# A change to a kernel

A Trainium2 kernel in Tile for eight cores. Each change is traced through the code before it is run; then its result is given, and at the end why.

## The inputs

From the reference program:

~~~python
kernel_name = 'mk_vit_tower_d1_tok_img768_r4_baa32f'
~~~

The reference program's inputs, by name, type and shape, before any split over the cores:

~~~text
x: bfloat16 [128, 3, 64, 64]
L0_tok_W: bfloat16 [192, 768]
L0_tok_b: bfloat16 [192]
L0_attn_W_attn: bfloat16 [192, 576]
L0_attn_b_attn: bfloat16 [576]
L0_attn_W_proj: bfloat16 [192, 192]
L0_attn_b_proj: bfloat16 [192]
L0_ffn_norm_scale: bfloat16 [192]
L0_ffn_gate_w: bfloat16 [16, 192]
L0_ffn_gate_b: bfloat16 [16]
L0_ffn_mlp1_w: bfloat16 [16, 768, 192]
L0_ffn_mlp1_b: bfloat16 [16, 768]
L0_ffn_mlp2_w: bfloat16 [16, 192, 384]
L0_ffn_mlp2_b: bfloat16 [16, 192]
~~~

## The kernel

This version passes the check below. Lines that stand in the diff are not repeated here, as marked.

~~~python
import math
import numpy as np
import ml_dtypes
from concourse import mybir
ACT = mybir.ActivationFunctionType
ALU = mybir.AluOpType
F32 = mybir.dt.float32
BF = mybir.dt.bfloat16
AX = mybir.AxisListType
# ... lines 10 to 16 stand in the diff
    return {
        "x": (ranks, None, None, None),
        "L0_ffn_mlp1_w": (ranks, None, None),
        "L0_ffn_mlp2_w": (ranks, None, None),
# ... lines 21 to 27 stand in the diff
    parts["bd"] = sel
    qm = np.zeros((128, 96), np.float32)
    for p in range(96):
        qm[p, (p // 16) * 16:(p // 16) * 16 + 16] = 1.0
    parts["qm"] = qm
    cl = np.zeros((128, 96), np.float32)
    cr = np.zeros((128, 16), np.float32)
    for j in range(16):
        cl[j, j::16] = 1.0
        cr[j, j + 1:] = -1e30
    parts["cl"] = cl
    parts["cr"] = cr
    inv = 1.0 / 10000.0 ** (np.arange(0, HD, 2, dtype=np.float32) / HD)
    fr = np.arange(T, dtype=np.float32)[:, None] * inv[None, :]
    sin = np.repeat(np.sin(fr), 2, axis=-1)
    sin[:, 0::2] *= -1.0
    st = np.zeros((128, 2, 16), np.float32)
    for p in range(96):
        st[p, 0] = sin[:, p % 16] * 0.25
        st[p, 1] = sin[:, p % 16]
    parts["sin"] = st.reshape(128, 32)
    offs, cols, o = {}, [], 0
    for k, v in parts.items():
        offs[k] = (o, o + v.shape[1])
        o += v.shape[1]
        cols.append(v)
    cos = _cos_table().view(np.uint16)
    offs["cos"] = (o, o + cos.shape[1])
    return offs, np.concatenate([np.concatenate(cols, axis=1).astype(ml_dtypes.bfloat16).view(np.uint16), cos], axis=1)
def _cos_table():
    inv = 1.0 / 10000.0 ** (np.arange(0, HD, 2, dtype=np.float32) / HD)
    fr = np.arange(T, dtype=np.float32)[:, None] * inv[None, :]
    cos = np.repeat(np.cos(fr), 2, axis=-1)
    ct = np.zeros((128, 2, 16), np.float32)
    for p in range(96):
        ct[p, 0] = cos[:, p % 16] * 0.25
        ct[p, 1] = cos[:, p % 16]
    return ct.reshape(128, 32).astype(np.float32)
def kernel(tc, ins, outs):
    nc = tc.nc
# ... lines 68 to 74 stand in the diff
        tc.sbuf_pool(name="moe", bufs=4) as mp,
        tc.psum_pool(name="ps", bufs=1) as pp,
    ):
        def bank(tag, shape, dt=F32):
            return pp.tile(shape, dt, name="ps_" + tag, tag=tag)
        x_sb = [cp.tile([64, 3, 512], BF, name=f"x_sb{u}") for u in range(2)]
# ... lines 81 to 127 stand in the diff
        nc.vector.memset(eps1[:], EPS)
        eps2 = cp.tile([128, 1], F32, name="eps2")
        nc.vector.memset(eps2[:], EPS * EPS)
        xnT, yT, tT, vaug = [], [], [], []
# ... lines 132 to 138 stand in the diff
            vaug.append(v_)
        pat = [cp.tile([128, 6, 128], BF, name=f"pat{u}") for u in range(2)]
        xr = [cp.tile([64, 3, 4, 128], BF, name=f"xr{u}") for u in range(2)]
# ... lines 142 to 185 stand in the diff
            r = ap.tile([128, 1], F32, name=f"r{nm}{u}")
            nc.scalar.activation(r[:], lv[:], ACT.Exp, scale=-0.5)
            return r
        def layer_stats(h, nm, u):
            st = ap.tile([128, 6], F32, name=f"st{nm}{u}")
            nc.vector.bn_stats(st[:], h[:])
# ... lines 192 to 201 stand in the diff
            xn = ap.tile([128, 192], BF, name=f"xn{u}")
# ... lines 203 to 287 stand in the diff
                n = rows[k]
                nc.tensor.matmul(gp[:], tT[u][0:n, k, :], gT[0:n, k, :], start=(k == 0), stop=(k == 1))
            m8 = ap.tile([128, 8], F32, name=f"m8{u}")
            nc.vector.max(m8[:], gp[:])
            nm = ap.tile([128, 1], F32, name=f"nm{u}")
            nc.vector.tensor_scalar(nm[:], m8[:, 0:1], -1.0, None, op0=ALU.mult)
            eg = ap.tile([128, 16], F32, name=f"eg{u}")
            nc.scalar.activation(eg[:], gp[:], ACT.Exp, bias=nm[:])
            em = ap.tile([128, 16], F32, name=f"em{u}")
            es = ap.tile([128, 1], F32, name=f"es{u}")
            nc.vector.scalar_tensor_tensor(em[:], gp[:], m8[:, 3:4], eg[:], op0=ALU.is_ge, op1=ALU.mult, accum_out=es[:])
            er = ap.tile([128, 1], F32, name=f"er{u}")
            nc.vector.reciprocal(er[:], es[:])
# ... lines 301 to 397 stand in the diff
~~~

## The check

Each version is built for the chip and then run in the instruction-level simulator with its race detector on. The run must end, and the outputs must be finite and agree with the reference within bounds. A version can fail by a data race, a semaphore race, a deadlock, NaN or inf, wrong values, a read of memory that it has not written, or a refusal by the build. The simulator fills memory that was never written with NaN and refuses most reads of bytes that still belong to an earlier tile. Tile gives a tile its slot at its first write; tiles of one tag take their slots in the order in which the code first writes them, while other ready work may be reordered; a deadlock over slots is found when the kernel is built. The race detector takes semaphore waits and drains, with what follows from them, as order. Queue order serves between TensorE's matmuls and transposes, except in the row-tile case below; on another engine it does not order a compute instruction's write after an earlier compute instruction's read, whatever the distance. It also counts as data races, when nothing orders them, two engines on one PSUM bank and 32-partition quadrant, reads included; two matmuls from different row tiles of one tiling mode into one bank and quadrant; and two Pool instructions in which different Q7 cores both read or both write the same 16 partitions, the cores being counted from each operand's start partition. A wait on an engine's compute instruction covers its earlier compute instructions. Most reads of SBUF or PSUM bytes last written under another tensor's name are refused, padding included.

## Change 1, to the kernel above

~~~diff
--- before.py
+++ after.py
@@ -10,7 +10,7 @@
 NH, HD, T, C, E = 12, 16, 16, 192, 16
 EPS = 1e-5
 ALPHA = 1.702
-SOLO = 4
+SOLO = 5
 GLU_CAP = ALPHA * 7.0 / (1.0 + math.exp(-ALPHA * 7.0))
 def input_shard_spec():
     ranks = ("core_a", "core_b", "hbm")
@@ -21,7 +21,6 @@
     }
 def _bf16_constants():
     parts = {}
-    parts["ident"] = np.eye(128, dtype=np.float32)
     sel = np.zeros((128, 128), np.float32)
     for p in range(128):
         sel[p, (p // 16) * 16:(p // 16) * 16 + 16] = 1.0
@@ -68,7 +67,8 @@
     out = outs[0]
     offs, cb = _bf16_constants()
     cb_d = nc.inline_tensor(cb, name="cb")
-    one_d = nc.inline_tensor(np.tile(np.array([0.0, 1.0], np.float32), 8 * 384).reshape(1, 8, 768).astype(ml_dtypes.bfloat16), name="oned")
+    id_d = nc.inline_tensor(np.eye(128, dtype=np.float32).astype(ml_dtypes.bfloat16), name="idd")
+    one_d = nc.inline_tensor(np.tile(np.repeat(np.array([0.0, 1.0], np.float32), 128), 48).reshape(1, 48, 256).astype(ml_dtypes.bfloat16), name="oned")
     with (
         tc.sbuf_pool(name="const", bufs=1) as cp,
         tc.sbuf_pool(name="act", bufs=1) as ap,
@@ -81,47 +81,53 @@
         xd = ins["x"][:, :, :, :].rearrange("b c h w -> c b (h w)")
         cbt = cp.tile([128, cb.shape[1]], mybir.dt.uint16, name="cbt")
         wk = cp.tile([96, 2, 768], BF, name="wk")
-        def load_x(u):
-            for c in range(3):
-                nc.sync.dma_start(out=x_sb[u][:, c, :], in_=xd[c, 8 * u:8 * u + 8].rearrange("b (y f) -> b y f", y=8))
-        nc.sync.dma_start(out=wk[:], in_=ins["L0_tok_W"][:, :].rearrange("(k p) f -> p k f", p=96))
-        nc.scalar.dma_start(out=cbt[:], in_=cb_d[:, :])
-        load_x(0)
-        K = {k: cbt[:, a:b].bitcast(F32 if k == "cos" else BF) for k, (a, b) in offs.items()}
-        ident = K["ident"]
-        cos = K["cos"].rearrange("p (a t) -> p a t", a=2)
-        row = lambda name: ins[name][:].rearrange("(a c) -> a c", a=1)
+        ident = cp.tile([128, 128], BF, name="ident")
         tokb = cp.tile([1, 192], BF, name="tokb")
-        nc.scalar.dma_start(out=tokb[:], in_=row("L0_tok_b"))
         w1n = cp.tile([128, 2, 6, 192], BF, name="w1n")
         w2n = cp.tile([96, 2, 2, 384], BF, name="w2n")
         wat = cp.tile([97, 2, 576], BF, name="wat")
-        load_x(1)
-        nc.sync.dma_start(out=w1n[:, 0], in_=ins["L0_ffn_mlp1_w"][0].rearrange("(t p) h -> p t h", p=128))
-        nc.scalar.dma_start(out=wat[0:96], in_=ins["L0_attn_W_attn"][:, :].rearrange("(k p) f -> p k f", p=96))
-        nc.sync.dma_start(out=wat[96:97, 1, :], in_=row("L0_attn_b_attn"))
-        nc.sync.dma_start(out=w2n[:], in_=ins["L0_ffn_mlp2_w"][:, :, :].rearrange("j (k p) i -> p j k i", p=96))
-        nc.sync.dma_start(out=w1n[:, 1], in_=ins["L0_ffn_mlp1_w"][1].rearrange("(t p) h -> p t h", p=128))
-        nc.scalar.preload_act_table_set("natural_log_exp_and_others")
         wpr = cp.tile([97, 2, 192], BF, name="wpr")
         gwn = cp.tile([16, 192], BF, name="gwn")
         nsr = cp.tile([1, 192], BF, name="nsr")
         gT = cp.tile([97, 2, 16], BF, name="gT")
-        W1 = [cp.tile([97, 8, 2 * 768], BF, name=f"W1_{j}") for j in range(2)]
-        W2 = [cp.tile([128, 8, 3 * 192], BF, name=f"W2_{j}") for j in range(2)]
+        b1n = cp.tile([16, 768], BF, name="b1n")
+        b1p = cp.tile([16, 768], BF, name="b1p")
         b2 = cp.tile([16, 192], BF, name="b2")
-        nc.sync.dma_start(out=wpr[0:96], in_=ins["L0_attn_W_proj"][:, :].rearrange("(k p) f -> p k f", p=96))
-        nc.sync.dma_start(out=wpr[96:97, 1, :], in_=row("L0_attn_b_proj"))
-        nc.sync.dma_start(out=gwn[:], in_=ins["L0_ffn_gate_w"][:, :])
-        nc.sync.dma_start(out=nsr[:], in_=row("L0_ffn_norm_scale"))
-        nc.sync.dma_start(out=gT[96:97, 1, :], in_=row("L0_ffn_gate_b"))
-        nc.sync.dma_start(out=b2[:], in_=ins["L0_ffn_mlp2_b"][:, :])
-        for j in range(2):
-            nc.sync.dma_start(
-                out=W1[j][96:97, :, 768:1536],
-                in_=ins["L0_ffn_mlp1_b"][:, :].rearrange("(r j) c -> j r c", j=2)[j:j + 1],
-            )
-            nc.sync.dma_start(out=W1[j][96:97, :, 0:768], in_=one_d[:, :, :])
+        W1 = cp.tile([97, 6, 8, 512], BF, name="W1")
+        W2 = cp.tile([128, 6, 8, 192], BF, name="W2")
+        row = lambda name: ins[name][:].rearrange("(a c) -> a c", a=1)
+        def load_x(eng, u, c):
+            eng.dma_start(out=x_sb[u][:, c, :], in_=xd[c, 8 * u:8 * u + 8].rearrange("b (y f) -> b y f", y=8))
+        sp, aq = nc.sync, nc.scalar
+        wkd = ins["L0_tok_W"][:, :].rearrange("(k p) f -> p k f", p=96)
+        load_x(sp, 0, 0)
+        aq.dma_start(out=ident[:], in_=id_d[:, :])
+        sp.dma_start(out=wk[:, 0], in_=wkd[:, 0])
+        aq.dma_start(out=wk[:, 1], in_=wkd[:, 1])
+        load_x(sp, 0, 1)
+        load_x(aq, 0, 2)
+        aq.dma_start(out=tokb[:], in_=row("L0_tok_b"))
+        sp.dma_start(out=wat[0:96], in_=ins["L0_attn_W_attn"][:, :].rearrange("(k p) f -> p k f", p=96))
+        aq.dma_start(out=w1n[:, 0], in_=ins["L0_ffn_mlp1_w"][0].rearrange("(p t) h -> p t h", p=128))
+        sp.dma_start(out=wat[96:97, 1, :], in_=row("L0_attn_b_attn"))
+        sp.dma_start(out=w2n[:], in_=ins["L0_ffn_mlp2_w"][:, :, :].rearrange("j (k p) i -> p j k i", p=96))
+        sp.dma_start(out=w1n[:, 1], in_=ins["L0_ffn_mlp1_w"][1].rearrange("(p t) h -> p t h", p=128))
+        aq.dma_start(out=cbt[:], in_=cb_d[:, :])
+        nc.scalar.preload_act_table_set("natural_log_exp_and_others")
+        for c in range(3):
+            load_x(sp, 1, c)
+        sp.dma_start(out=gwn[:], in_=ins["L0_ffn_gate_w"][:, :])
+        sp.dma_start(out=nsr[:], in_=row("L0_ffn_norm_scale"))
+        sp.dma_start(out=wpr[0:96], in_=ins["L0_attn_W_proj"][:, :].rearrange("(k p) f -> p k f", p=96))
+        sp.dma_start(out=wpr[96:97, 1, :], in_=row("L0_attn_b_proj"))
+        sp.dma_start(out=b1n[:], in_=ins["L0_ffn_mlp1_b"][:, :])
+        sp.dma_start(out=gT[96:97, 1, :], in_=row("L0_ffn_gate_b"))
+        sp.dma_start(out=b2[:], in_=ins["L0_ffn_mlp2_b"][:, :])
+        W1r = W1[:].rearrange("p c r (k f) -> p c r k f", k=2)
+        sp.dma_start(out=W1r[96:97, :, :, 0, :].rearrange("p c r f -> p (c r) f"), in_=one_d[:, :, :])
+        K = {k: cbt[:, a:b].bitcast(F32 if k == "cos" else BF) for k, (a, b) in offs.items()}
+        cosT = K["cos"].rearrange("p (a t) -> p a t", a=2)
+        sinT = K["sin"].rearrange("p (a t) -> p a t", a=2)
         ones = cp.tile([1, 128], BF, name="ones")
         nc.vector.memset(ones[:], 1.0)
         eps1 = cp.tile([128, 1], F32, name="eps1")
@@ -132,7 +138,7 @@
         for u in range(2):
             for lst, nm in ((xnT, "xnT"), (yT, "yT"), (tT, "tT")):
                 t_ = cp.tile([97, 2, 128], BF, name=f"{nm}{u}")
-                nc.gpsimd.memset(t_[96:97, :, :], 1.0)
+                nc.vector.memset(t_[96:97, :, :], 1.0)
                 lst.append(t_)
             v_ = cp.tile([128, NH, 17], BF, name=f"vaug{u}")
             nc.gpsimd.memset(v_[:, :, 16:17], 1.0)
@@ -142,44 +148,49 @@
         wkT = cp.tile([128, 6, 192], BF, name="wkT")
         acc = [None, None]
         wv = wk[:].rearrange("p k (s f c) -> p k s f c", s=2, c=3)
-        def tok_weights():
-            for hf in range(2):
-                ps = bank(("A1", "B1")[hf], [128, 3, 192], BF)
-                for m in range(3):
-                    c, s = divmod(3 * hf + m, 2)
-                    for k in range(2):
-                        nc.tensor.transpose(ps[:, m, k * 96:(k + 1) * 96], wv[:, k, s, :, c], ident[0:96, 0:96])
-                nc.vector.tensor_copy(wkT[:, 3 * hf:3 * hf + 3, :], ps[:])
+        def tok_weights(c):
+            ps = bank(("A1", "B1", "T1")[c], [128, 2, 192], BF)
+            for s in range(2):
+                for k in range(2):
+                    nc.tensor.transpose(ps[:, s, k * 96:(k + 1) * 96], wv[:, k, s, :, c], ident[0:96, 0:96])
+            eng = nc.vector.tensor_copy if c == 1 else nc.scalar.copy
+            eng(out=wkT[:, 2 * c:2 * c + 2, :], in_=ps[:])
+        def reorder(u, c, eng):
+            xv = x_sb[u][:].rearrange("p c (r w q) -> p c w r q", r=8, w=4, q=16)
+            eng.tensor_copy(out=xr[u][:, c].rearrange("p w (r q) -> p w r q", q=16), in_=xv[:, c])
+        def patches(u, c):
+            ps = bank((f"T{u}", f"A{u}", f"B{u}")[c], [128, 4, 64], BF)
+            for w in range(4):
+                nc.tensor.transpose(ps[:, w, :], xr[u][:, c, w, :], ident[0:64, 0:64])
+            src = ps[:].rearrange("p w (b s) -> p s b w", s=2)
+            dst = pat[u][:, 2 * c:2 * c + 2, :].rearrange("p s (b w) -> p s b w", w=4)
+            if c == 1:
+                nc.scalar.copy(out=dst, in_=src)
+            else:
+                nc.vector.tensor_copy(out=dst, in_=src)
         def embed(u):
-            xv = x_sb[u][:].rearrange("p c (r w q) -> p c w r q", r=8, w=4, q=16)
             h = bank(f"acc{u}", [128, 192])
-            for c in range(3):
-                nc.vector.tensor_copy(xr[u][:, c].rearrange("p w (r q) -> p w r q", q=16), xv[:, c])
-            for c in range(3):
-                ps = bank((f"T{u}", f"A{u}", f"B{u}")[c], [128, 4, 64], BF)
-                for w in range(4):
-                    nc.tensor.transpose(ps[:, w, :], xr[u][:, c, w, :], ident[0:64, 0:64])
-                src = ps[:].rearrange("p w (b s) -> p s b w", s=2)
-                dst = pat[u][:, 2 * c:2 * c + 2, :].rearrange("p s (b w) -> p s b w", w=4)
-                if c != 1:
-                    nc.scalar.copy(out=dst, in_=src)
-                else:
-                    nc.vector.tensor_copy(dst, src)
             nc.tensor.matmul(h[:], ones[:], tokb[:], start=True, stop=False)
             for ch in range(6):
                 nc.tensor.matmul(h[:], pat[u][:, ch, :], wkT[:, ch, :], start=False, stop=(ch == 5))
             acc[u] = h
         wrot = cp.tile([97, 2, 384], BF, name="wrot")
-        rv = wrot[:].rearrange("p k (i g) -> p k i g", g=2)
-        av = wat[:, :, 0:384].rearrange("p k (i g) -> p k i g", g=2)
-        for g in range(2):
-            nc.gpsimd.tensor_copy(rv[0:96, :, :, g], av[0:96, :, :, 1 - g])
-            nc.gpsimd.tensor_copy(rv[96:97, 1, :, g], av[96:97, 1, :, 1 - g])
         nsc = cp.tile([96, 2], F32, name="nsc")
-        m1 = [cp.tile([96, 2, 768], BF, name=f"m1_{j}") for j in range(2)]
-        m2 = [cp.tile([128, 3, 192], BF, name=f"m2_{j}") for j in range(2)]
+        m1 = cp.tile([96, 6, 512], BF, name="m1")
+        m2 = cp.tile([128, 6, 192], BF, name="m2")
         og = [cp.tile([64, 8, 384], BF, name=f"og{u}") for u in range(2)]
         rows = (96, 97)
+        def rotated():
+            rv = wrot[:].rearrange("p k (i g) -> p k i g", g=2)
+            av = wat[:, :, 0:384].rearrange("p k (i g) -> p k i g", g=2)
+            for g in range(2):
+                nc.gpsimd.tensor_copy(rv[0:96, :, :, g], av[0:96, :, :, 1 - g])
+                nc.gpsimd.tensor_copy(rv[96:97, 1, :, g], av[96:97, 1, :, 1 - g])
+        def bias_rows():
+            nc.gpsimd.tensor_copy(b1p[:].rearrange("e (t p) -> e t p", t=6), b1n[:].rearrange("e (p t) -> e t p", t=6))
+            for pc in range(6):
+                j, a = divmod(pc, 3)
+                nc.sync.dma_start(out=W1r[96:97, pc, :, 1, :], in_=b1p[j:16:2, a * 256:(a + 1) * 256])
         def rsq(var, scale, eps, nm, u):
             lv = ap.tile([128, 1], F32, name=f"lv{nm}{u}")
             nc.scalar.activation(lv[:], var, ACT.Ln, scale=scale, bias=eps[:])
@@ -192,10 +203,11 @@
             mv = ap.tile([128, 2], F32, name=f"mv{nm}{u}")
             nc.vector.bn_aggr(mv[:], st[:])
             return mv
-        combT, xn2s = [None, None], [None, None]
+        xn2s, bcs = [None, None], [None, None]
+        order = [2 * r + j for j in range(2) for r in range(8)]
         def phase_a(u):
             A, B, Tb = f"A{u}", f"B{u}", f"T{u}"
-            embed(u)
+            AB = (A, B)
             h = acc[u]
             mv = layer_stats(h, "a", u)
             rstd = rsq(mv[:, 1:2], 1.0, eps1, "a", u)
@@ -203,85 +215,90 @@
             nc.vector.tensor_scalar(xn[:], h[:], mv[:, 0:1], rstd[:], op0=ALU.subtract, op1=ALU.mult)
             ps = bank(Tb, [96, 2, 128], BF)
             for k in range(2):
-                nc.tensor.transpose(ps[:, k, :], xn[:, k * 96:(k + 1) * 96], ident)
+                nc.tensor.transpose(ps[:, k, :], xn[:, k * 96:(k + 1) * 96], ident[:])
             nc.vector.tensor_copy(xnT[u][0:96], ps[:])
             X = xnT[u]
-            rt = bank(A, [96, 2, 2, 128])
-            qk = bank(B, [96, 2, 2, 128])
-            for dst, wsrc in ((rt, wrot), (qk, wat)):
-                for a in range(2):
-                    for g in range(2):
+            pq = []
+            for g in range(2):
+                p_ = bank(AB[g], [96, 2, 2, 128])
+                for i_, wsrc in ((0, wrot), (1, wat)):
+                    for a in range(2):
                         o = a * 192 + g * 96
                         for k in range(2):
                             n = rows[k]
-                            nc.tensor.matmul(dst[:, a, g, :], wsrc[0:n, k, o:o + 96], X[0:n, k, :], start=(k == 0), stop=(k == 1))
+                            nc.tensor.matmul(p_[:, i_, a, :], wsrc[0:n, k, o:o + 96], X[0:n, k, :], start=(k == 0), stop=(k == 1))
+                pq.append(p_)
             vp = bank(Tb, [128, 192])
             for k in range(2):
                 n = rows[k]
                 nc.tensor.matmul(vp[:], X[0:n, k, :], wat[0:n, k, 384:576], start=(k == 0), stop=(k == 1))
-            rb = ap.tile([96, 2, 2, 128], BF, name=f"rb{u}")
-            nc.scalar.copy(out=rb[:], in_=rt[:])
-            qc = ap.tile([96, 2, 2, 128], BF, name=f"qc{u}")
-            g4 = lambda t_: t_.rearrange("p a g (b t) -> p a (g b) t", t=16)
-            nc.vector.tensor_tensor(g4(qc[:]), g4(qk[:]), cos[0:96].unsqueeze(2).broadcast_to([96, 2, 16, 16]), op=ALU.mult)
-            sin = K["sin"][0:96].rearrange("p (a t) -> p a t", a=2)
-            nc.vector.tensor_tensor(g4(rb[:]), g4(rb[:]), sin.unsqueeze(2).broadcast_to([96, 2, 16, 16]), op=ALU.mult)
-            nc.vector.tensor_tensor(qc[:], qc[:], rb[:], op=ALU.add)
+            t4 = lambda t_: t_.rearrange("p a (b t) -> p a b t", t=16)
+            qcs, qxs, scs, prs = [], [], [], []
+            rbs = []
+            for g in range(2):
+                rb = ap.tile([96, 2, 128], BF, name=f"rb{u}{g}")
+                nc.scalar.copy(out=rb[:], in_=pq[g][:, 0])
+                rbs.append(rb)
             nc.scalar.copy(out=vaug[u][:, :, 0:16], in_=vp[:].rearrange("p (h d) -> p h d", d=16))
-            qx = ap.tile([96, 16, 6, 16], BF, name=f"qx{u}")
-            nc.vector.tensor_tensor(
-                qx[:],
-                qc[:, 0].rearrange("p g (b t) -> p (g b) t", t=16).unsqueeze(2).broadcast_to([96, 16, 6, 16]),
-                K["qm"][0:96].rearrange("p (h t) -> p h t", t=16).unsqueeze(1).broadcast_to([96, 16, 6, 16]),
-                op=ALU.mult,
-            )
-            sc = bank(A, [96, 16, 16])
-            nc.tensor.matmul(sc[:], K["cl"][0:16, :], K["cr"][0:16].unsqueeze(1).broadcast_to([16, 16, 16]), start=True, stop=False, skip_group_check=True)
             for g in range(2):
+                qc = ap.tile([96, 2, 128], BF, name=f"qc{u}{g}")
+                tab = lambda t_: t_[0:96].unsqueeze(2).broadcast_to([96, 2, 8, 16])
+                nc.vector.tensor_tensor(t4(qc[:]), t4(pq[g][:, 1]), tab(cosT), op=ALU.mult)
+                nc.vector.tensor_tensor(t4(rbs[g][:]), t4(rbs[g][:]), tab(sinT), op=ALU.mult)
+                nc.vector.tensor_tensor(qc[:], qc[:], rbs[g][:], op=ALU.add)
+                qcs.append(qc)
+                qx = ap.tile([96, 8, 6, 16], BF, name=f"qx{u}{g}")
+                nc.vector.tensor_tensor(
+                    qx[:],
+                    qc[:, 0].rearrange("p (b t) -> p b t", t=16).unsqueeze(2).broadcast_to([96, 8, 6, 16]),
+                    K["qm"][0:96].rearrange("p (h t) -> p h t", t=16).unsqueeze(1).broadcast_to([96, 8, 6, 16]),
+                    op=ALU.mult,
+                )
+                sc = bank(AB[g], [96, 8, 16])
+                nc.tensor.matmul(sc[:], K["cl"][0:16, :], K["cr"][0:16].unsqueeze(1).broadcast_to([16, 8, 16]), start=True, stop=False, skip_group_check=True)
                 for b in range(8):
-                    i = g * 8 + b
                     nc.tensor.matmul(
-                        sc[:, i, :], qx[:, i].rearrange("p h t -> p (h t)"), qc[:, 1, g, b * 16:(b + 1) * 16],
-                        start=False, stop=(i == 15), skip_group_check=True)
-            mx = ap.tile([96, 16], F32, name=f"mx{u}")
-            nc.vector.tensor_reduce(mx[:], sc[:], axis=AX.X, op=ALU.max)
-            sd = ap.tile([96, 16, 16], F32, name=f"sd{u}")
-            nc.vector.tensor_tensor(sd[:], sc[:], mx[:].unsqueeze(2).broadcast_to([96, 16, 16]), op=ALU.subtract)
-            pr = ap.tile([96, 2, 128], BF, name=f"pr{u}")
-            nc.scalar.activation(pr[:].rearrange("p g c -> p (g c)"), sd[:].rearrange("p a b -> p (a b)"), ACT.Exp)
-            pT = bank(Tb, [128, 2, 96], BF)
+                        sc[:, b, :], qx[:, b].rearrange("p h t -> p (h t)"), qc[:, 1, b * 16:(b + 1) * 16],
+                        start=False, stop=(b == 7), skip_group_check=True)
+                scs.append(sc)
+            yn = ap.tile([128, 12, 16], BF, name=f"yn{u}")
             for g in range(2):
-                nc.tensor.transpose(pT[:, g, :], pr[:, g, :], ident[0:96, 0:96])
-            pTs = ap.tile([128, 192], BF, name=f"pTs{u}")
-            nc.vector.tensor_copy(pTs[:], pT[:].rearrange("p g c -> p (g c)"))
-            px = ap.tile([128, 12, 8, 16], BF, name=f"px{u}")
-            nc.vector.tensor_tensor(
-                px[:],
-                pTs[:].rearrange("p (h t) -> p h t", t=16).unsqueeze(2).broadcast_to([128, 12, 8, 16]),
-                K["bd"].rearrange("p (b t) -> p b t", t=16).unsqueeze(1).broadcast_to([128, 12, 8, 16]),
-                op=ALU.mult,
-            )
-            y = bank(B, [128, 12, 17])
-            for hh in range(NH):
-                nc.tensor.matmul(y[:, hh, :], px[:, hh].rearrange("p b t -> p (b t)"), vaug[u][:, hh, :], start=True, stop=True)
-            rs = ap.tile([128, 12, 1], F32, name=f"rs{u}")
-            nc.vector.reciprocal(rs[:], y[:, :, 16:17])
-            yn = ap.tile([128, 12, 16], BF, name=f"yn{u}")
-            nc.vector.tensor_tensor(yn[:], y[:, :, 0:16], rs[:].broadcast_to([128, 12, 16]), op=ALU.mult)
-            ps = bank(Tb, [96, 2, 128], BF)
-            for k in range(2):
-                nc.tensor.transpose(ps[:, k, :], yn[:].rearrange("p h d -> p (h d)")[:, k * 96:(k + 1) * 96], ident)
-            nc.vector.tensor_copy(yT[u][0:96], ps[:])
-            for k in range(2):
-                n = rows[k]
-                nc.tensor.matmul(h[:], yT[u][0:n, k, :], wpr[0:n, k, :], start=False, stop=(k == 1), skip_group_check=True)
+                sc = scs[g]
+                mx = ap.tile([96, 8], F32, name=f"mx{u}{g}")
+                nc.vector.tensor_reduce(mx[:], sc[:], axis=AX.X, op=ALU.max)
+                sd = ap.tile([96, 8, 16], F32, name=f"sd{u}{g}")
+                nc.vector.tensor_tensor(sd[:], sc[:], mx[:].unsqueeze(2).broadcast_to([96, 8, 16]), op=ALU.subtract)
+                pr = ap.tile([96, 128], BF, name=f"pr{u}{g}")
+                nc.scalar.activation(pr[:], sd[:].rearrange("p a b -> p (a b)"), ACT.Exp)
+                pT = bank(Tb, [128, 96], BF)
+                nc.tensor.transpose(pT[:], pr[:], ident[0:96, 0:96])
+                pTs = ap.tile([128, 96], BF, name=f"pTs{u}{g}")
+                nc.scalar.copy(out=pTs[:], in_=pT[:])
+                px = ap.tile([128, 6, 8, 16], BF, name=f"px{u}{g}")
+                nc.vector.tensor_tensor(
+                    px[:],
+                    pTs[:].rearrange("p (h t) -> p h t", t=16).unsqueeze(2).broadcast_to([128, 6, 8, 16]),
+                    K["bd"].rearrange("p (b t) -> p b t", t=16).unsqueeze(1).broadcast_to([128, 6, 8, 16]),
+                    op=ALU.mult,
+                )
+                y = bank(AB[g], [128, 6, 17])
+                for hh in range(6):
+                    nc.tensor.matmul(y[:, hh, :], px[:, hh].rearrange("p b t -> p (b t)"), vaug[u][:, 6 * g + hh, :], start=True, stop=True)
+                rs = ap.tile([128, 6, 1], F32, name=f"rs{u}{g}")
+                nc.vector.reciprocal(rs[:], y[:, :, 16:17])
+                nc.vector.tensor_tensor(yn[:, 6 * g:6 * g + 6], y[:, :, 0:16], rs[:].broadcast_to([128, 6, 16]), op=ALU.mult)
+                ps = bank(Tb, [96, 128], BF)
+                nc.tensor.transpose(ps[:], yn[:].rearrange("p h d -> p (h d)")[:, g * 96:(g + 1) * 96], ident[:])
+                nc.scalar.copy(out=yT[u][0:96, g, :], in_=ps[:])
+                n = rows[g]
+                nc.tensor.matmul(h[:], yT[u][0:n, g, :], wpr[0:n, g, :], start=False, stop=(g == 1), skip_group_check=True)
             mv = layer_stats(h, "b", u)
             fac = rsq(mv[:, 1:2], 1.0 + EPS, eps2, "b", u)
             tn = ap.tile([128, 192], BF, name=f"tn{u}")
             nc.vector.tensor_scalar(tn[:], h[:], mv[:, 0:1], fac[:], op0=ALU.subtract, op1=ALU.mult)
             ps = bank(Tb, [96, 2, 128], BF)
             for k in range(2):
-                nc.tensor.transpose(ps[:, k, :], tn[:, k * 96:(k + 1) * 96], ident)
+                nc.tensor.transpose(ps[:, k, :], tn[:, k * 96:(k + 1) * 96], ident[:])
             nc.vector.tensor_tensor(tT[u][0:96], ps[:], nsc[:].unsqueeze(2).broadcast_to([96, 2, 128]), op=ALU.mult)
             gp = bank(Tb, [128, 16])
             for k in range(2):
@@ -301,97 +318,113 @@
             cb_ = ap.tile([128, 16], BF, name=f"comb{u}")
             nc.vector.tensor_scalar(cb_[:], em[:], er[:], None, op0=ALU.mult)
             ps = bank(Tb, [16, 128], BF)
-            nc.tensor.transpose(ps[:], cb_[:], ident)
+            nc.tensor.transpose(ps[:], cb_[:], ident[:])
             ct = ap.tile([16, 128], BF, name=f"combT{u}")
             nc.vector.tensor_copy(ct[:], ps[:])
-            combT[u] = ct
             rstd2 = rsq(mv[:, 1:2], 1.0, eps1, "c", u)
             x2 = ap.tile([128, 192], F32, name=f"xn2{u}")
             nc.vector.tensor_scalar(x2[:], h[:], mv[:, 0:1], rstd2[:], op0=ALU.subtract, op1=ALU.mult)
             xn2s[u] = x2
+            nc.tensor.matmul(h[:], ct[:], b2[:], start=False, stop=False, skip_group_check=True)
+            bs = ap.tile([128, 16, 128], BF, name=f"bcs{u}")
+            for n_ in range(4):
+                bc = bank((Tb, A, Tb, B)[n_], [128, 4, 128])
+                for q in range(4):
+                    e = order[4 * n_ + q]
+                    nc.tensor.matmul(bc[:, q, :], ident[0:16, e:e + 1].broadcast_to([16, 128]), ct[:], start=True, stop=True)
+                nc.scalar.activation(bs[:, 4 * n_:4 * n_ + 4, :], bc[:], ACT.Copy, scale=1.0 / ALPHA)
+            bcs[u] = bs
         def small_prep():
-            ps = bank("A1", [96, 2, 16], BF)
+            ps = bank("T1", [96, 2, 16], BF)
             for k in range(2):
                 nc.tensor.transpose(ps[:, k, :], gwn[:, k * 96:(k + 1) * 96], ident[0:16, 0:16])
             nc.scalar.copy(out=gT[0:96, :, :], in_=ps[:])
-            ps = bank("B1", [96, 2])
+            ps = bank("T1", [96, 2])
             for k in range(2):
                 nc.tensor.matmul(ps[:, k:k + 1], nsr[:, k * 96:(k + 1) * 96], ones[:, 0:1], start=True, stop=True)
             nc.scalar.copy(out=nsc[:], in_=ps[:])
-        def weight_prep():
-            flip = 0
-            for j in range(2):
-                for k in range(2):
-                    ps = bank(("A1", "B1")[flip % 2], [96, 768], BF)
-                    flip += 1
-                    for t in range(6):
-                        nc.tensor.transpose(ps[:, t * 128:(t + 1) * 128], w1n[:, j, t, k * 96:(k + 1) * 96], ident)
-                    nc.scalar.copy(out=m1[j][:, k, :], in_=ps[:])
-                ps = bank(("A1", "B1")[flip % 2], [128, 3, 192], BF)
-                flip += 1
-                for t in range(3):
-                    for k in range(2):
-                        nc.tensor.transpose(ps[:, t, k * 96:(k + 1) * 96], w2n[:, j, k, t * 128:(t + 1) * 128], ident[0:96, 0:96])
-                nc.vector.tensor_copy(m2[j][:], ps[:])
-        order = [2 * r + j for j in range(2) for r in range(8)]
+        def weight_piece(pc):
+            j, a = divmod(pc, 3)
+            ps = bank("A1", [96, 4, 128], BF)
+            for k in range(2):
+                for g in range(2):
+                    nc.tensor.transpose(ps[:, 2 * k + g, :], w1n[:, j, 2 * a + g, k * 96:(k + 1) * 96], ident[:])
+            nc.scalar.copy(out=m1[:, pc], in_=ps[:].rearrange("p t c -> p (t c)"))
+            ps = bank("B1", [128, 192], BF)
+            for k in range(2):
+                nc.tensor.transpose(ps[:, k * 96:(k + 1) * 96], w2n[:, j, k, a:384:3], ident[0:96, 0:96])
+            nc.scalar.copy(out=m2[:, pc], in_=ps[:])
+        spin = [0]
         def moe(u, cc):
             h = acc[u]
-            nc.tensor.matmul(h[:], combT[u][:], b2[:], start=False, stop=False, skip_group_check=True)
-            for n_, e in enumerate(order):
-                r, j = divmod(e, 2)
-                sb = n_ % 2 if (u == 1 or n_ >= SOLO) else 0
-                if n_ % 4 == 0:
-                    bc = bank(f"T{u}", [128, 4, 128])
+            for n_ in range(12):
+                pc, hf = divmod(n_, 2)
+                j = pc // 3
+                tags = ("A0", "B0", "T0") if (u == 0 and n_ < SOLO) else ("A0", "B0", "T0", "A1", "B1", "T1")
+                nxt = []
+                for _ in range(2):
+                    nxt.append(tags[spin[0] % len(tags)])
+                    spin[0] += 1
+                gl = bank(nxt[0], [128, 4, 128])
+                ln = bank(nxt[1], [128, 4, 128])
+                for g, dst in ((0, gl), (1, ln)):
                     for q in range(4):
-                        nc.tensor.matmul(bc[:, q, :], ident[0:16, order[n_ + q]:order[n_ + q] + 1].broadcast_to([16, 128]), combT[u][:], start=True, stop=True)
-                    bcs = mp.tile([128, 4, 128], BF, name="bcs")
-                    nc.scalar.activation(bcs[:], bc[:], ACT.Copy, scale=1.0 / ALPHA)
-                w1e = W1[j][:, r, :].rearrange("p (k i g) -> p k g i", k=2, g=2)
-                gl = bank(f"A{sb}", [128, 3, 128])
-                ln = bank(f"B{sb}", [128, 3, 128])
-                for g, dst in ((0, gl), (1, ln)):
-                    for t in range(3):
                         for k in range(2):
-                            nc.tensor.matmul(dst[:, t, :], w1e[0:97, k, g, t * 128:(t + 1) * 128], tT[u][0:97, k, :], start=(k == 0), stop=(k == 1))
-                s_ = mp.tile([128, 3, 128], BF, name="s")
+                            o = k * 256 + g * 128
+                            nc.tensor.matmul(dst[:, q, :], W1[0:97, pc, 4 * hf + q, o:o + 128], tT[u][0:97, k, :], start=(k == 0), stop=(k == 1))
+                s_ = mp.tile([128, 4, 128], BF, name="s")
                 nc.scalar.activation(s_[:], gl[:], ACT.Silu, scale=ALPHA)
-                l_ = mp.tile([128, 3, 128], BF, name="l")
-                nc.vector.tensor_scalar(l_[:], ln[:], -6.0, 8.0, op0=ALU.max, op1=ALU.min)
-                l2 = mp.tile([128, 3, 128], BF, name="l2")
-                nc.gpsimd.tensor_tensor(l2[:], l_[:], bcs[:, n_ % 4].unsqueeze(1).broadcast_to([128, 3, 128]), op=ALU.mult)
-                s2 = mp.tile([128, 3, 128], BF, name="s2")
+                l_ = mp.tile([128, 4, 128], BF, name="l")
+                if n_ % 2 == 0:
+                    nc.vector.tensor_scalar(l_[:], ln[:], -6.0, 8.0, op0=ALU.max, op1=ALU.min)
+                else:
+                    l0 = mp.tile([128, 4, 128], BF, name="l0")
+                    nc.scalar.copy(out=l0[:], in_=ln[:])
+                    nc.vector.tensor_scalar(l_[:], l0[:], -6.0, 8.0, op0=ALU.max, op1=ALU.min)
+                l2 = mp.tile([128, 4, 128], BF, name="l2")
+                nc.gpsimd.tensor_tensor(l2[:], l_[:], bcs[u][:, 8 * j + 4 * hf:8 * j + 4 * hf + 4, :], op=ALU.mult)
+                s2 = mp.tile([128, 4, 128], BF, name="s2")
                 nc.vector.tensor_scalar(s2[:], s_[:], GLU_CAP, None, op0=ALU.min)
-                a_ = mp.tile([128, 3, 128], BF, name="a")
+                a_ = mp.tile([128, 4, 128], BF, name="a")
                 nc.vector.tensor_tensor(a_[:], s2[:], l2[:], op=ALU.mult)
-                w2e = W2[j][:, r, :].rearrange("p (t h) -> p t h", t=3)
-                for t in range(3):
-                    nc.tensor.matmul(h[:], a_[:, t, :], w2e[:, t, :], start=False, stop=(t == 2 and n_ == 15), skip_group_check=True)
+                for q in range(4):
+                    nc.tensor.matmul(h[:], a_[:, q, :], W2[:, pc, 4 * hf + q, :], start=False, stop=(n_ == 11 and q == 3), skip_group_check=True)
             ob = ap.tile([128, 192], BF, name=f"ob{u}")
             nc.vector.tensor_tensor(ob[:], h[:], xn2s[u][:], op=ALU.add)
             ogv = og[u][:].rearrange("q r (w f) -> q r w f", w=2)
-            inc = cc.remote_dma_broadcast_einops(ogv, ob[:], remote_sem=cc.sems[4 + u], repeat="R (q w) f -> S q R w f", sizes={"w": 2})
-            cc.wait_inc(cc.sems[4 + u], inc, acquire=[og[u][:]])
+            inc = cc.remote_dma_broadcast_einops(ogv, ob[:], remote_sem=cc.sems[6 + u], repeat="R (q w) f -> S q R w f", sizes={"w": 2})
+            cc.wait_inc(cc.sems[6 + u], inc, acquire=[og[u][:]])
             nc.sync.dma_start(
                 out=out[:, :, :].rearrange("(r u b) (n w) c -> u (b n) r (w c)", r=8, u=2, w=2)[u],
                 in_=og[u][:],
             )
-        tok_weights()
+        for c in range(3):
+            reorder(0, c, nc.vector)
+            tok_weights(c)
+        for c in range(3):
+            patches(0, c)
+        rotated()
+        embed(0)
         with tc.collective(
             replica_groups=[list(range(8))],
-            shared_outs=[W1[0][0:96], W2[0][:], W1[1][0:96], W2[1][:], og[0][:], og[1][:]],
-            sems=6,
+            shared_outs=[W1[0:96], W2[:], og[0][:], og[1][:]],
+            sems=8,
         ) as cc:
+            phase_a(0)
+            incs = []
+            for pc in range(6):
+                weight_piece(pc)
+                i1 = cc.remote_dma_broadcast_einops(W1[0:96, pc], m1[:, pc], remote_sem=cc.sems[pc], repeat="R p f -> S p R f")
+                i2 = cc.remote_dma_broadcast_einops(W2[:, pc], m2[:, pc], remote_sem=cc.sems[pc], repeat="R p f -> S p R f")
+                incs.append(i1 + i2)
             small_prep()
-            phase_a(0)
-            weight_prep()
-            incs = []
-            for j in range(2):
-                incs.append((2 * j, W1[j][0:96], cc.remote_dma_broadcast_einops(
-                    W1[j][0:96], m1[j][:].rearrange("p k c -> p (k c)"), remote_sem=cc.sems[2 * j], repeat="R p f -> S p R f")))
-                incs.append((2 * j + 1, W2[j][:], cc.remote_dma_broadcast_einops(
-                    W2[j][:], m2[j][:].rearrange("p t h -> p (t h)"), remote_sem=cc.sems[2 * j + 1], repeat="R p f -> S p R f")))
-            for i, dst, inc in incs:
-                cc.wait_inc(cc.sems[i], inc, acquire=[dst])
+            bias_rows()
+            for pc in range(6):
+                cc.wait_inc(cc.sems[pc], incs[pc], acquire=[W1[0:96, pc], W2[:, pc]])
+            for c in range(3):
+                reorder(1, c, nc.gpsimd)
+                patches(1, c)
+            embed(1)
             phase_a(1)
             for u in range(2):
                 moe(u, cc)
~~~

### Trace

1. Hunks in order, no judgement.
- `SOLO` 4 to 5; `ident` leaves `parts` and becomes a [128,128] BF tile fed by `id_d`; `one_d` becomes [1,48,256].
- Loads are re-ordered over the sync and scalar queues. `w1n` is read as `(p t) h`. `b1n`, `b1p`, `W1 [97,6,8,512]` and `W2 [128,6,8,192]` are new.
- The row-96 ones of `xnT`, `yT`, `tT` move from Pool to Vector.
- `tok_weights(c)` uses A1, B1, T1; `reorder`, `patches` and `embed` are split; `rotated` and `bias_rows` are functions.
- `phase_a` works per head group g in banks A and B, with `bcs` and the `b2` matmul at its end.
- `small_prep` uses T1; `weight_piece` uses A1 and B1; `moe` runs 12 trips.
- The main body is re-ordered; semaphores go from 6 to 8.

2. Constants. The widths are now bd 128, qm 96, cl 96, cr 16, sin 32, which is 368 columns. `cos` starts at byte 736, a multiple of 4, so the F32 view is element aligned. `cosT[0:96].unsqueeze(2)` is [96,2,1,16] and broadcasts to [96,2,8,16], the shape of `t4(pq[g][:, 1])`.

3. Does the new weight order still pair gate and linear rows? With `(p t)` and t = 2a+g, the source row is 6p+2a+g, so hidden unit 3p+a, half g. `weight_piece` writes block 2k+g of `m1`, and `moe` reads `o = k * 256 + g * 128`. For `W2`, `a:384:3` takes units a+3p, which is the same unit on partition p. Trip pc=0 has j=0, a=0; pc=4 has j=1, a=1; pc=5 has j=1, a=2. These agree.

4. Row 96 of `W1`. The k=0 half receives 128 zeros and then 128 ones, so g=0 gets 0 and g=1 gets 1, as the old alternating 0, 1 pattern gave. The k=1 half comes from `b1p[j:16:2, a*256:(a+1)*256]`: experts 2r+j, columns (2a+g)*128+p, and `b1p` was filled from `b1n` column 6p+t. Values agree. The source is [8,256] and the destination [1,8,256]; counts match at 2048, but the ranks differ, which is left as a doubt. The partition step of 2 is in dim 0 of a DMA, where the Trainium skill's DMA page takes the partition from.

5. PSUM tags. A0, B0, T0, A1, B1, T1, acc0, acc1 are eight banks; the largest tile [128,4,128] F32 is 2048 bytes, one bank. In `phase_a`, `sc` for g=0 takes A after `pq[0]` has been read by its `rb` copy and its `qc` multiply, both earlier in the code. `y` takes A after the `sd` subtract. `pT` takes T after the `vaug` copy. No tile waits on a reader that the code places after the next tile of its tag.

6. Accumulation in `h`. `embed` opens with `start=True` over all 192 columns; later matmuls into `acc{u}` have `start=False`. The skill's PSUM page says such a write adds where the bit is set, and no other tile uses that bank, so its bits stay. The `ct`/`b2` matmul comes after the `x2` read in code order, and Tile orders the write after that read.

7. `moe` indices. n_=0: pc=0, hf=0, j=0, experts r=0..3, `bcs` columns 0..3. n_=6: pc=3, hf=0, j=1, columns 8..11. n_=11: pc=5, hf=1, columns 12..15, and `stop` at q=3. `order[8j+r]` is 2r+j, so gates match. Semaphores 0..5 each take two broadcasts and wait for `i1 + i2`; 6 and 7 serve the outputs. No wait accepts a partial sum.

8. Main body, moved calls. The new order within the collective is `phase_a(0)`, six `weight_piece` calls, `small_prep()`, `bias_rows()`, the waits, then image 1. Before, `small_prep()` stood in front of `phase_a(0)`. Which tiles does `small_prep` write? `nc.scalar.copy(out=gT[0:96, :, :], in_=ps[:])` and `nc.scalar.copy(out=nsc[:], in_=ps[:])`. These are their only writers, apart from the DMA into `gT[96:97, 1, :]`.

9. Does `phase_a(0)` read them? It holds `nc.vector.tensor_tensor(tT[u][0:96], ps[:], nsc[:].unsqueeze(2).broadcast_to([96, 2, 128]), op=ALU.mult)`, unconditionally, for u=0. It then runs `nc.tensor.matmul(gp[:], tT[u][0:n, k, :], gT[0:n, k, :], ...)`, with n=96 at k=0. Could a scheduler move `small_prep` up? Dependences follow the traced order: a read traced before a write makes the write wait for the read, not the other way round. So the read of `nsc` has no producer at all. `nsc = cp.tile([96, 2], F32, name="nsc")` only names the tile, and its slot comes with a first write that lies later.

10. Is there an earlier write hidden in the setup? Every line between the `nsc` tile and the main body is in the diff or in the printed context: `rotated` writes `wrot`, `bias_rows` writes `b1p` and row 96 of `W1`. None touches `nsc` or `gT[0:96]`. The read meets never-written memory on every schedule, either as a refusal of an unwritten tile or as NaN fill in the simulator.

11. Remaining places. `rotated` precedes `phase_a(0)`, so `wrot` has a writer first; `wrot` row 96 at k=0 is never read, since `rows[0]` is 96. `reorder(1, c, nc.gpsimd)` touches SBUF only. `weight_piece` reads `w1n` and `w2n` after their loads, and `W1` pieces are read only after their acquire.

12. Weighing. The rank difference in step 4 is only possible; the read of `nsc`, followed by `gT[0:96]`, before `small_prep` is certain. It should surface as a read of unwritten memory, with a NaN further on only if that read were let through. The forecast is a failure by such a read in `phase_a(0)`.

Verdict before the run: it reads memory that it has not written, or goes out of bounds (chance of passing: 3 in 100).

### Result

The version read memory that it had not written, or went out of bounds.

~~~text
concourse.bass_interp.WorkerFailure: Worker process crashed during simulation: 1 (exit code 1), 2 (exit code 1), 3 (exit code 1), 4 (exit code 1), 5 (exit code 1), 6 (exit code 1), 7 (exit code 1), 8 (exit code 1)
Worker 1 raised RuntimeError: Attempt to read data for sbuf tensor nsc_177 (id: 41) accessed memory that's uninitialized
(The other workers' errors are in this exception's `raised`, and on stderr.)
~~~

## Trying a fix

Step 9 of the trace found this fault: the message's `nsc_177` is the tile `nsc`, read for `tT[u][0:96]` before `small_prep()` is traced. The rows `gT[0:96]` share the slip. Calling `small_prep()` before `phase_a(0)`, as the passing version did, gives both a producer.

~~~diff
--- before.py
+++ after.py
@@ -411,4 +411,5 @@
             sems=8,
         ) as cc:
+            small_prep()
             phase_a(0)
             incs = []
@@ -418,5 +419,4 @@
                 i2 = cc.remote_dma_broadcast_einops(W2[:, pc], m2[:, pc], remote_sem=cc.sems[pc], repeat="R p f -> S p R f")
                 incs.append(i1 + i2)
-            small_prep()
             bias_rows()
             for pc in range(6):
~~~

With `small_prep()` first, the reads of `nsc` and `gT[0:96]` follow their only writers. Its two `T1` tiles come after the copy in `tok_weights(2)` and before `patches(1, 0)`, so no bank gains a live tile. The build had already passed, which settles the DMA ranks. The indices of `W1`, `W2` and `bcs` agree on a recount. What remains is a race or a value error that the early stop hid, in the collective or in `moe`. Chance of passing: 86 in 100.

The patched version passed the check.

The message names the unwritten read of `nsc` alone; that of `gT[0:96]` follows from the code. With both reads given a writer the check finds no other fault; the patched version was not run on a chip. The patch cures the fault. It gives up the late place of `small_prep()`, so in code order its transposes and matmuls, which read `gwn` and `nsr`, again stand ahead of `phase_a(0)`; `embed(0)` now comes before them. Beside `rotated()`, before the collective, would be another place for the call; no run tested it.

## Why change 1 failed

The rule is the check's: a read needs an earlier write. Tile takes its dependences from the traced order, so a copy traced after the read can only be made to follow it. Before the change, `small_prep()` stood ahead of `phase_a(0)`, and both tiles had their writer first.

A chip would be harmed by the code's own order: `tT` would be scaled, and the gate computed, from whatever SBUF held (not run).

The trace in hindsight. The forecast before the run was right, with the message's cause. Step 9 decided it, and step 8 supplied the moved call and the writers; both hold. Recounted: 128+96+96+16+32 is 368 columns, with `cos` at byte 736; eight PSUM tags; [128,4,128] F32 is 2048 bytes per partition. The rank doubt of step 4 is settled: the cores reached simulation, and the patched version keeps that DMA and passes. The remaining changes, among them the new weight order, the `moe` indices and the shared semaphores, passed with it.

To carry over. When a setup call is moved past a phase, list every tile it writes and find each tile's first reader in code order; under Tile a later write cannot serve an earlier traced read.
